# A change to a kernel

A Trainium2 kernel in raw Bass. Each change is traced through the code before it is run; then its result is given, and at the end why.

## The inputs

The reference program's inputs, by name, type and shape:

~~~text
x: float32 [3125, 64]
src: int32 [103125]
dst: int32 [103125]
edge_attr_64: float32 [103125, 64]
edge_attr_9: float32 [103125, 9]
L0_gnn_W_l: float32 [64, 64]
L0_gnn_b_l: float32 [64]
L0_gnn_W_r: float32 [64, 64]
L0_gnn_gamma: float32 [64]
L0_gnn_beta: float32 [64]
L1_gnn_W: float32 [64, 64]
L1_gnn_b: float32 [64]
L2_gnn_Wq: float32 [64, 128]
L2_gnn_Cqk: float32 [64, 9, 128]
L2_gnn_Cv: float32 [64, 9, 128]
L2_gnn_k_w1: float32 [64, 64]
L2_gnn_k_b1: float32 [64]
L2_gnn_k_w2: float32 [64, 128]
L2_gnn_k_b2: float32 [128]
L2_gnn_v_w1: float32 [64, 64]
L2_gnn_v_b1: float32 [64]
L2_gnn_v_w2: float32 [64, 128]
L2_gnn_v_b2: float32 [128]
L2_gnn_W_out: float32 [128, 64]
L2_gnn_W_self: float32 [64, 64]
L2_gnn_gamma: float32 [64]
L2_gnn_beta: float32 [64]
L3_gnn_W_msg: float32 [128, 64]
L3_gnn_b_msg: float32 [64]
L3_gnn_W_upd: float32 [128, 64]
L3_gnn_b_upd: float32 [64]
~~~

## The kernel

This version passes the check below. Parts that the changes do not touch are left out, as marked.

~~~python
from contextlib import ExitStack
import concourse.bass as bass
from concourse import mybir
F32 = mybir.dt.float32
F32R = mybir.dt.float32r
BF16 = mybir.dt.bfloat16
I32 = mybir.dt.int32
ALU = mybir.AluOpType
ACT = mybir.ActivationFunctionType
AX_X = mybir.AxisListType.X
P = 128
D = 64
N = 3125
E = 103125
TG = 4
GE = TG * P
G = 2 * (-(-E // (2 * GE)))
T = G * TG
EP = T * P
NB = 26
NP = NB * P
PADN = 3200
NC = 8
CW = NP // NC
S_SH = 9
KC = 5
H = 8
DH = 16
HD = H * DH
EPS = 1e-5
DST_SCALE = 2.0 ** 113
LOWEST = -1e38
assert PADN + P <= NP and PADN >= N and NC * CW == NP and CW <= 512
class Phase:
    sems = []
    def __init__(self, nc, ctx, name):
        self.nc, self.ctx, self.name = nc, ctx, name
    def sem(self, name):
        handle = self.nc.alloc_semaphore(f"{self.name}_{name}")
        self.sems.append(handle)
        return handle
    def sb(self, name, shape, dt=F32):
        return self.ctx.enter_context(self.nc.sbuf_tensor(f"{self.name}_{name}", shape, dt))
    def ps(self, name, shape):
        return self.ctx.enter_context(self.nc.psum_tensor(f"{self.name}_{name}", shape, F32))
def recycle(nc):
    nc.clear_and_free_semaphores(Phase.sems)
    Phase.sems.clear()
    nc.all_engine_barrier()
def setup(nc, dram, sb):
    with ExitStack() as ctx:
# ... lines 52 to 66 left out
        before = ph.sb("before", [1, 1])
# ... lines 68 to 71 left out
        paths = {name: ph.sb(name, [P, KC, HD]) for name in ("L2_Cqk", "L2_Cv")}
# ... lines 73 to 100 left out
        def _(sp):
            for to, frm in loads:
                sp.dma_start(to, frm).then_inc(loaded, 16)
            sp.wait_ge(scaled_done, 2)
            sp.dma_start(dram["dst_scaled"][1:1 + EP].rearrange("(p t) -> p t", p=P), line_scaled[:]).then_inc(scaled_out, 16)
            sp.dma_start(dram["dst_scaled"][0:1].rearrange("(p t) -> p t", p=1), before[:]).then_inc(scaled_out, 16)
            sp.wait_ge(scaled_out, 32)
# ... lines 108 to 129 left out
        def _(dve):
# ... lines 131 to 135 left out
            for k, name in enumerate(("L2_Cqk", "L2_Cv")):
                dve.tensor_copy(sb[name + "_hi"][:], paths[name][:]).then_inc(split, 1)
                dve.wait_ge(split, k + 1)
                dve.tensor_tensor(sb[name + "_lo"][:], paths[name][:], sb[name + "_hi"][:].bitcast(F32), ALU.subtract)
            dve.tensor_scalar(line_scaled[:], line_cur[:], DST_SCALE, None, ALU.mult).then_inc(scaled_done, 1)
            dve.memset(before[:], -DST_SCALE).then_inc(scaled_done, 1)
            dve.tensor_scalar(tmp_i[:], sb["src_i"][:, 0:T], 7, None, ALU.logical_shift_right).then_inc(step, 1)
# ... lines 143 to 153 left out
            for k in range(2):
                cols = slice(k * half, (k + 1) * half)
                dve.tensor_tensor(sb["dst_local"][:, cols], dst_f[:, cols], base_ps[:, k, 0:half],
                                  ALU.subtract).then_inc(tables_done, 1)
                dve.tensor_scalar(sb["node_of_part"][:, cols], base_ps[:, k, 0:half], sb["iota_col"][:, 0:1],
                                  DST_SCALE, ALU.add, ALU.mult).then_inc(tables_done, 1)
        @block.tensor
        def _(pe):
            pe.wait_ge(step, 2)
            pe.wait_ge(dst_float, 1)
            half = T // 2
            for k in range(2):
                mm = nc.tensor.matmul(base_ps[:, k, 0:half], first_row[:], dst_f[:, k * half:(k + 1) * half],
                                      start=True, stop=True)
            mm.then_inc(base_bcast, 1)
def window_bases(nc, engine, sb, first_tile):
    return nc.values_load_multi_w_load_instructions(
        sb["dst_i"][0:1, bass.ds(first_tile, TG)], engines=[engine], min_val=0, max_val=PADN,
        skip_runtime_bounds_check_because="dst holds node numbers below N, and PADN")[1]
def sum_loop(nc, name, dram_table, sb, acc, counts):
    M = D + 1 if counts else D
    with ExitStack() as ctx:
# ... lines 176 to 197 left out
        @block.scalar
        def _(act):
            def stage(g, n, p, first):
                if not first:
                    act.wait_ge(rows_in[p], 64 * n)
                nc.scalar.copy(idx[p][:], sb["src_i"][:, bass.ds(TG * g, TG)]).then_inc(idx_ready[p], 1)
            for p in range(2):
                stage(p, 0, p, True)
            with act.Fori(1, G // 2) as n:
                for p in range(2):
                    stage(2 * n + p, n, p, False)
# ... lines 209 to 211 left out
            def gather(g, n, p, first):
                pool.wait_ge(idx_ready[p], n + 1)
                if not first:
                    pool.wait_ge(sums_ready, g - 1)
                pool.sem_inc(pool_go, 1)
                for t in range(TG):
                    pool.indirect_dma_start(
                        rows[p][:, t, 0:D], None, dram_table,
                        bass.IndirectOffsetOnAxis(ap=idx[p][:, t:t + 1], axis=0)).then_inc(rows_in[p], 16)
# ... lines 221 to 249 left out
            def add(g, p):
                bases = window_bases(nc, mybir.EngineType.DVE, sb, TG * g)
                for t in range(TG):
                    base = bases[t]
                    if t == 0:
                        dve.wait_ge(sums_ready, g + 1)
                    if not (isinstance(g, int) and g == 0 and t == 0):
                        dve.wait_ge(added, TG * g + t)
                    dve.tensor_tensor(acc[0:M, bass.ds(base, P)], acc[0:M, bass.ds(base, P)], sums[p][0:M, t, :],
                                      ALU.add).then_inc(added, 1)
# ... lines 260 to 301 left out
            def _(sp):
                sp.wait_ge(hist_copied, 1)
                sp.dma_start(dram_deg_of(sb), sb["out_deg"][:]).then_inc(sb["deg_out_sem"], 16)
                sp.wait_ge(sb["deg_out_sem"], 16)
def dram_deg_of(sb):
    return sb["dram_out_deg"].rearrange("(a b) -> a b", a=NB)
def chunks(ps, rows=D):
    return ps[0:rows, :, 0:CW]
def nodes(t, rows=D):
    return t[0:rows, :].rearrange("p (c w) -> p c w", c=NC)
def node_products(nc, ps, terms, rows=D):
    for c in range(NC):
        for k, (w, x) in enumerate(terms):
            mm = nc.tensor.matmul(ps[0:rows, c, 0:CW], w, x[:, c * CW:(c + 1) * CW],
                                  start=(k == 0), stop=(k == len(terms) - 1))
    return mm
def count_reciprocals(nc, sb):
    with ExitStack() as ctx:
# ... lines 320 to 325 left out
        def _(sp):
            sp.dma_start(deg[:], sb["dram_out_deg"].partition_broadcast(D)).then_inc(deg_in, 16)
        @block.tensor
        def _(pe):
            node_products(nc, ps, [(sb["cnt_spread"][:], sb["acc"][0:D + 1, :])]).then_inc(spread, 1)
        @block.vector
        def _(dve):
            dve.wait_ge(spread, 1)
            dve.tensor_scalar(nodes(sb["rec_in"]), chunks(ps), 1.0, None, ALU.max).then_inc(step, 1)
            dve.wait_ge(deg_in, 16)
            dve.tensor_scalar(deg[:], deg[:], 1.0, None, ALU.max).then_inc(step, 1)
            dve.wait_ge(step, 2)
            dve.reciprocal(sb["rec_in"][:], sb["rec_in"][:]).then_inc(rec_done, 1)
            dve.reciprocal(deg[:], deg[:]).then_inc(src_rec, 1)
        @block.scalar
        def _(act):
            act.wait_ge(rec_done, 1)
            nc.scalar.activation(sb["rsqrt_in"][:], sb["rec_in"][:], ACT.Sqrt).then_inc(step, 1)
            act.wait_ge(src_rec, 1)
            nc.scalar.activation(sb["rsqrt_out"][:], deg[:], ACT.Sqrt).then_inc(step, 1)
def node_linear(nc, name, sb, acc, factor, terms, bias, out, relu=False):
    with ExitStack() as ctx:
# ... lines 348 to 353 left out
        def _(dve):
            dve.tensor_tensor(agg[:], acc[0:D, :], factor[:], ALU.mult).then_inc(scaled, 1)
        @block.tensor
        def _(pe):
            pe.wait_ge(scaled, 1)
            node_products(nc, ps, [(w, agg[:] if x is None else x) for w, x in terms]).then_inc(summed, 1)
        @block.scalar
        def _(act):
            act.wait_ge(summed, 1)
            nc.scalar.activation(nodes(out), chunks(ps), ACT.Relu if relu else ACT.Identity,
                                 bias=bias[:, 0:1]).then_inc(done, 1)
def batch_norm(nc, name, sb, h, gamma, beta, relu):
    with ExitStack() as ctx:
# ... lines 367 to 373 left out
        def _(dve):
            dve.tensor_reduce(total, h[:, 0:N], AX_X, ALU.add).then_inc(step, 1)
            dve.wait_ge(step, 1)
            dve.tensor_scalar(mean, total, 1.0 / N, None, ALU.mult).then_inc(step, 1)
            dve.wait_ge(step, 2)
            dve.tensor_scalar(h[:], h[:], mean, None, ALU.subtract).then_inc(step, 1)
            dve.wait_ge(step, 3)
            dve.tensor_tensor(sq[:], h[:, 0:N], h[:, 0:N], ALU.mult).then_inc(step, 1)
            dve.wait_ge(step, 4)
            dve.tensor_reduce(sqsum, sq[:], AX_X, ALU.add).then_inc(step, 1)
            dve.wait_ge(step, 5)
            dve.tensor_scalar(var, sqsum, 1.0 / N, EPS, ALU.mult, ALU.add).then_inc(var_done, 1)
            dve.wait_ge(std_done, 1)
            dve.reciprocal(rstd, std).then_inc(step, 1)
            dve.wait_ge(step, 6)
            dve.tensor_tensor(scale, rstd, gamma[:], ALU.mult).then_inc(affine, 1)
        @block.scalar
        def _(act):
            act.wait_ge(var_done, 1)
            nc.scalar.activation(std, var, ACT.Sqrt).then_inc(std_done, 1)
            act.wait_ge(affine, 1)
            nc.scalar.activation(h[:], h[:], ACT.Relu if relu else ACT.Identity, bias=beta[:, 0:1],
                                 scale=scale).then_inc(std_done, 1)
def add_layer_norm(nc, name, sb, x, h):
    with ExitStack() as ctx:
# ... lines 399 to 405 left out
        def _(dve):
            dve.tensor_tensor(x[:], x[:], h[:], ALU.add).then_inc(sum_done, 1)
            dve.wait_ge(mean_done, 1)
            dve.tensor_tensor(nodes(x), nodes(x), chunks(ps), ALU.subtract).then_inc(step, 1)
            dve.wait_ge(step, 1)
            dve.tensor_tensor(sq[:], x[:], x[:], ALU.mult).then_inc(sq_done, 1)
            dve.wait_ge(var_done, 1)
            dve.tensor_scalar(nodes(sq), chunks(ps), EPS, None, ALU.add).then_inc(step, 1)
            dve.wait_ge(std_done, 1)
            dve.reciprocal(sq[:], sq[:]).then_inc(step, 1)
            dve.wait_ge(step, 3)
            dve.tensor_tensor(x[:], x[:], sq[:], ALU.mult).then_inc(done, 1)
        @block.tensor
        def _(pe):
            pe.wait_ge(sum_done, 1)
            node_products(nc, ps, [(sb["mean_mat"][:], x)]).then_inc(mean_done, 1)
            pe.wait_ge(sq_done, 1)
            node_products(nc, ps, [(sb["mean_mat"][:], sq)]).then_inc(var_done, 1)
        @block.scalar
        def _(act):
            act.wait_ge(step, 2)
            nc.scalar.activation(sq[:], sq[:], ACT.Sqrt).then_inc(std_done, 1)
def write_rows(nc, name, sb, x, terms, width, outs, factor=None, bias=None):
    with ExitStack() as ctx:
# ... lines 430 to 438 left out
        def _(dve):
            if factor is None:
                dve.tensor_copy(xs[:], x[:]).then_inc(scaled, 1)
            else:
                dve.tensor_tensor(xs[:], x[:], factor[:], ALU.mult).then_inc(scaled, 1)
            for r, blocks in enumerate(rounds):
                dve.wait_ge(made, r + 1)
# ... lines 446 to 448 left out
                if bias is None:
                    dve.tensor_copy(dst, src).then_inc(copied, 1)
                else:
                    nc.vector.tensor_copy(dst[:, :, 0:D], src[:, :, 0:D])
                    dve.tensor_tensor(dst[:, :, D:2 * D], src[:, :, D:2 * D],
                                      bias[:].unsqueeze(1).to_broadcast([P, k, D]), ALU.add).then_inc(copied, 1)
        @block.tensor
        def _(pe):
            pe.wait_ge(scaled, 1)
            for r, blocks in enumerate(rounds):
                if r >= 2:
                    pe.wait_ge(copied, r - 1)
                for b in blocks:
                    at = (b - blocks[0]) * width
                    for col, w in terms:
                        o = ps[:, r % 2, at + col:at + col + (D if w is None else w.shape[1])]
                        if w is None:
                            mm = nc.tensor.transpose(o, xs[:, b * P:(b + 1) * P], sb["ident"][0:D, 0:D])
                        else:
                            mm = nc.tensor.matmul(o, xs[:, b * P:(b + 1) * P], w, start=True, stop=True)
                mm.then_inc(made, 1)
        @block.sync
        def _(sp):
            sp.wait_ge(copied, len(rounds))
            n = 0
            for to, col, w in outs:
                full = to.shape[0] // P
                sp.dma_start(to[0:full * P, :].rearrange("(b p) f -> p b f", p=P),
                             rows[:, 0:full, col:col + w]).then_inc(out_sem, 16)
                n += 16
                if to.shape[0] % P:
                    sp.dma_start(to[full * P:, :], rows[0:to.shape[0] % P, full, col:col + w]).then_inc(out_sem, 16)
                    n += 16
            sp.wait_ge(out_sem, n)
def attention_loop(nc, dram, sb):
    with ExitStack() as ctx:
# ... lines 485 to 488 left out
        feat_in = [ph.sem(f"feat_in{p}") for p in two]
        sh_in = [ph.sem(f"sh_in{p}") for p in two]
        dst_in = [ph.sem(f"dst_in{p}") for p in two]
        qwin_in = [ph.sem(f"qwin_in{p}") for p in two]
        xt_ps, hid_ps, q_ps, w_ps, k_ps, v_ps, vt_ps, attn_ps, sum_ps = (
            ph.sem(n) for n in ("xt_ps", "hid_ps", "q_ps", "w_ps", "k_ps", "v_ps", "vt_ps", "attn_ps", "sum_ps"))
        (pick_ready, z_ready, low_ready, ran, topped, shifted, onehot_ready, kw_ready, u_ready, vw_ready,
         dve_set) = (
            ph.sem(n) for n in ("pick_ready", "z_ready", "low_ready", "ran", "topped", "shifted", "onehot_ready",
                                "kw_ready", "u_ready", "vw_ready", "dve_set"))
        xt_sb, hid_sb, w_sb, ex_sb, vt_sb, sum_sb, high_sb = (
            ph.sem(n) for n in ("xt_sb", "hid_sb", "w_sb", "ex_sb", "vt_sb", "sum_sb", "high_sb"))
        masked, vx_ready = ph.sem("masked"), ph.sem("vx_ready")
        added, acc_clear = ph.sem("added"), ph.sem("acc_clear")
        STEPS = 2 + 2 * TG
# ... lines 504 to 506 left out
        feat = [ph.sb(f"feat{p}", [D, GE]) for p in two]
        sh = [ph.sb(f"sh{p}", [P, KC, GE]) for p in two]
        dst = [ph.sb(f"dst{p}", [P, GE + 1]) for p in two]
        qwin = [ph.sb(f"qwin{p}", [P, TG, HD]) for p in two]
        xt = [ph.sb(f"xt{p}", [P, GE]) for p in two]
        z = ph.sb("z", [P, 2, GE])
        z_hi = [ph.sb(f"z_hi{p}", [P, KC, GE], F32R) for p in two]
        z_lo = [ph.sb(f"z_lo{p}", [P, KC - 1, GE], F32R) for p in two]
        hid = [ph.sb(f"hid{p}", [P, GE]) for p in two]
        wk = ph.sb("wk", [P, GE])
# ... lines 517 to 524 left out
        top = ph.sb("top", [P, GE])
        ex = [ph.sb(f"ex{p}", [P, GE + 1]) for p in two]
        zero = ph.sb("zero", [P, 1])
        vt = ph.sb("vt", [P, TG, HD])
        et = ph.sb("et", [P, TG, HD])
        sums = [ph.sb(f"sums{p}", [P, TG, P]) for p in two]
        dens = [ph.sb(f"dens{p}", [P, TG, P]) for p in two]
        b_xt, b_hid_vt, b_q, b_wk_sum, b_wv_den, b_k, b_v, b_attn = (
            ph.ps(n, [P, 512]) for n in ("b_xt", "b_hid_vt", "b_q", "b_wk_sum", "b_wv_den", "b_k", "b_v", "b_attn"))
        block = ctx.enter_context(nc.Block())
        def run_rounds(eng, prepare, body):
            prepare(0, 0, 0)
            body(0, 0, 0, True, True, False)
            body(1, 0, 1, True, True, True)
            body(2, 1, 0, True, True, True)
            body(3, 1, 1, True, True, True)
            with eng.Fori(2, G // 2 - 1) as n:
                for p in two:
                    body(2 * n + p, n, p, True, True, True)
            body(G - 2, G // 2 - 1, 0, True, True, True)
            body(G - 1, G // 2 - 1, 1, False, True, True)
            body(G, G // 2, 0, False, False, True)
        def after(g, n, p):
            return g + 1, n + p, 1 - p
        def is_first(g, k):
            return isinstance(g, int) and g == k
        @block.scalar
        def _(act):
            def stage_idx(g, p):
                nc.scalar.copy(idx[p][:], sb["src_i"][:, bass.ds(TG * g, TG)]).then_inc(idx_ready[p], 1)
            def prepare(g, n, p):
                act.wait_ge(xt_ps, g + 1)
                nc.scalar.copy(xt[p][:], b_xt[:]).then_inc(xt_sb, 1)
                stage_idx(g + 2, p)
                act.wait_ge(hid_ps, g + 1)
                nc.scalar.activation(hid[p][:], b_hid_vt[:], ACT.Relu, bias=sb["L2_b1"][:, 0:1]).then_inc(hid_sb, 1)
                high(g, p, 0)
            def high(g, p, c):
                act.wait_ge(z_ready, KC * g + c + 1)
                nc.scalar.copy(z_hi[p][:, c, :], z[:, c % 2, :]).then_inc(high_sb, 1)
            def body(g, n, p, next, front, back):
                q = 1 - p
                if back:
                    act.wait_ge(shifted, 2 * g)
                    nc.scalar.activation(ex[q][:], ex[q][:], ACT.Exp).then_inc(ex_sb, 1)
                if next:
                    prepare(*after(g, n, p))
                if next:
                    high(g + 1, q, 1)
                if front:
                    act.wait_ge(w_ps, g + 1)
                    if not is_first(g, 0):
                        act.wait_ge(vw_ready, g)
                    nc.scalar.activation(wk[:], b_wk_sum[:], ACT.Identity, bias=sb["L2_k_b2"][:, 0:1]).then_inc(w_sb, 1)
                    nc.scalar.activation(wv[:], b_wv_den[:], ACT.Identity, bias=sb["L2_v_b2"][:, 0:1]).then_inc(w_sb, 1)
                if next:
                    for c in range(2, KC):
                        high(g + 1, q, c)
                if back:
                    act.wait_ge(vt_ps, g)
                    nc.scalar.copy(vt[:], b_hid_vt[:].rearrange("p (t c) -> p t c", t=TG)).then_inc(vt_sb, 1)
                    nc.scalar.copy(et[:], b_wv_den[:].rearrange("p (t c) -> p t c", t=TG)).then_inc(vt_sb, 1)
                    act.wait_ge(sum_ps, g)
                    if not (is_first(g, 1) or is_first(g, 2)):
                        act.wait_ge(added, STEPS * (g - 2))
                    nc.scalar.copy(sums[q][:], b_wk_sum[:].rearrange("p (t c) -> p t c", t=TG)).then_inc(sum_sb, 1)
                    nc.scalar.copy(dens[q][:], b_wv_den[:].rearrange("p (t c) -> p t c", t=TG)).then_inc(sum_sb, 1)
            def first(g, n, p):
                prepare(g, n, p)
                for c in range(1, KC):
                    high(g, p, c)
            stage_idx(0, 0)
            stage_idx(1, 1)
            run_rounds(act, first, body)
        @block.gpsimd
        def _(pool):
            def gather(g, n, p, first):
                pool.wait_ge(idx_ready[p], n + 1)
                if not first:
                    pool.wait_ge(xt_ps, g - 1)
                pool.sem_inc(pool_go, 1)
                for t in range(TG):
                    pool.indirect_dma_start(
                        rows[p][:, t, :], None, dram["x_twice"],
                        bass.IndirectOffsetOnAxis(ap=idx[p][:, t:t + 1], axis=0)).then_inc(rows_in[p], 16)
            def add(g, p):
                bases = window_bases(nc, mybir.EngineType.Pool, sb, TG * g)
                factor = ex[p][:, GE:GE + 1]
                steps = [(sb["acc"], bases[0], 1, factor, ALU.mult), (sb["den"], bases[0], 1, factor, ALU.mult)]
                for t in range(TG):
                    steps.append((sb["acc"], bases[t], P, sums[p][:, t, :], ALU.add))
                    steps.append((sb["den"], bases[t], P, dens[p][:, t, :], ALU.add))
                pool.wait_ge(sum_sb, 2 * (g + 1))
                for k, (acc, base, width, term, op) in enumerate(steps):
                    if k >= 2:
                        pool.wait_ge(added, STEPS * g + k - 1)
                    elif not is_first(g, 0):
                        pool.wait_ge(added, STEPS * g)
                    pool.sem_inc(pool_go, 1)
# ... lines 624 to 627 left out
            def make_mask(g, n, p, first):
                pool.wait_ge(dst_in[p], 16 * (n + 1))
                if not first:
                    pool.wait_ge(topped, g - 1)
                pool.tensor_tensor(mask[p][:, 0:GE], dst[p][:, 0:GE], dst[p][:, 1:GE + 1], ALU.subtract).then_inc(masked, 1)
            def weigh(g, p):
                pool.wait_ge(ex_sb, g + 1)
                pool.wait_ge(vw_ready, g + 1)
                if not is_first(g, 0):
                    pool.wait_ge(vt_ps, g)
                pool.tensor_tensor(vx[:], ex[p][:, 0:GE], vw[p][:], ALU.mult).then_inc(vx_ready, 1)
            for p in two:
                gather(p, 0, p, True)
# ... lines 641 to 665 left out
        def _(sp):
            def load(g, n, p, first):
                edges = bass.ds(g * GE, GE)
                if not first:
                    sp.wait_ge(hid_ps, g - 1)
                sp.dma_start(feat[p][:], dram["edge_feat"][:, edges]).then_inc(feat_in[p], 16)
                bases = window_bases(nc, mybir.EngineType.SP, sb, TG * g)
                if not first:
                    sp.wait_ge(z_ready, KC * (g - 1))
                for k in two:
                    sp.dma_start(sh[p][k * D:(k + 1) * D, :, :], dram["edge_sh"][k::2, edges].partition_broadcast(D)
                                 ).then_inc(sh_in[p], 16)
                if not first:
                    sp.wait_ge(masked, g - 1)
                    sp.wait_ge(pick_ready, g - 1)
                sp.dma_start(dst[p][:], dram["dst_scaled"][bass.ds(g * GE, GE + 1)].partition_broadcast(P)
                             ).then_inc(dst_in[p], 16)
                if not first:
                    sp.wait_ge(q_ps, g - 1)
                for t in range(TG):
                    sp.dma_start(qwin[p][:, t, :], dram["q_rows"][bass.ds(bases[t], P), :]).then_inc(qwin_in[p], 16)
            for p in two:
                load(p, 0, p, True)
            with sp.Fori(1, G // 2) as n:
                for p in two:
                    load(2 * n + p, n, p, False)
        @block.tensor
        def _(pe):
            def prepare(g, n, p):
                pe.wait_ge(rows_in[p], 64 * (n + 1))
                if not is_first(g, 0):
                    pe.wait_ge(xt_sb, g)
                for t in range(TG):
                    mm = nc.tensor.transpose(b_xt[:, t * P:(t + 1) * P], rows[p][:, t, :], sb["ident"][:])
                mm.then_inc(xt_ps, 1)
                if is_first(g, 1) or is_first(g, 2):
                    pe.wait_ge(hid_sb, g)
                pe.wait_ge(feat_in[p], 16 * (n + 1))
                nc.tensor.matmul(b_hid_vt[:], sb["L2_w1"][:], feat[p][:], start=True, stop=True).then_inc(hid_ps, 1)
            def pick_q(g, n, p):
                pe.wait_ge(qwin_in[p], 64 * (n + 1))
                pe.wait_ge(pick_ready, g + 1)
                for t in range(TG):
                    mm = nc.tensor.matmul(b_q[:, t * P:(t + 1) * P], qwin[p][:, t, :], pick[:, t, :],
                                          start=True, stop=True)
                mm.then_inc(q_ps, 1)
            def split_product(bank, name, p):
                hi, lo = sb[name + "_hi"], sb[name + "_lo"]
                for c in range(KC - 1):
                    nc.tensor.matmul(bank[:], hi[:, c, :], z_hi[p][:, c, :], start=(c == 0), stop=False)
                    nc.tensor.matmul(bank[:], lo[:, c, :], z_hi[p][:, c, :], start=False, stop=False)
                    nc.tensor.matmul(bank[:], hi[:, c, :], z_lo[p][:, c, :], start=False, stop=False)
                nc.tensor.matmul(bank[:], hi[:, KC - 1, :], z_hi[p][:, KC - 1, :], start=False, stop=False)
                return nc.tensor.matmul(bank[:], lo[0:D, KC - 1, :], z_hi[p][0:D, KC - 1, :], start=False, stop=True)
            def body(g, n, p, next, front, back):
                q = 1 - p
                if next:
                    prepare(*after(g, n, p))
                if front:
                    pe.wait_ge(hid_sb, g + 1)
                    if back and not is_first(g, 1):
                        pe.wait_ge(sum_sb, 2 * (g - 1))
                        pe.sem_inc(pe_go, 1)
                    nc.tensor.matmul(b_wk_sum[:], sb["L2_w2"][0:D, :], hid[p][0:D, :], start=True, stop=True)
                    nc.tensor.matmul(b_wv_den[:], sb["L2_w2"][D:P, :], hid[p][D:P, :], start=True,
                                     stop=True).then_inc(w_ps, 1)
                    pe.wait_ge(low_ready, KC * (g + 1))
                    split_product(b_k, "L2_Cqk", p).then_inc(k_ps, 1)
                    if back:
                        pe.wait_ge(vw_ready, g)
                    split_product(b_v, "L2_Cv", p).then_inc(v_ps, 1)
                if back:
                    pe.wait_ge(vx_ready, g)
                    if front:
                        pe.wait_ge(w_sb, 2 * (g + 1))
                    if next:
                        pe.wait_ge(hid_sb, g + 2)
                    for t in range(TG):
                        nc.tensor.transpose(b_hid_vt[:, t * P:(t + 1) * P], vx[:, t * P:(t + 1) * P], sb["ident"][:])
                    for t in range(TG):
                        mm = nc.tensor.transpose(b_wv_den[:, t * P:(t + 1) * P], ex[q][:, t * P:(t + 1) * P],
                                                 sb["ident"][:])
                    mm.then_inc(vt_ps, 1)
                if front:
                    pe.wait_ge(u_ready, g + 1)
                    nc.tensor.matmul(b_attn[:], sb["head_sum"][:], u[:], start=True, stop=True).then_inc(attn_ps, 1)
                if next:
                    pick_q(*after(g, n, p))
                if back:
                    pe.wait_ge(vt_sb, 2 * g)
                    pe.wait_ge(onehot_ready, g)
                    for t in range(TG):
                        nc.tensor.matmul(b_wk_sum[:, t * P:(t + 1) * P], vt[:, t, :], onehot[:, t, :],
                                         start=True, stop=True)
                    for t in range(TG):
                        mm = nc.tensor.matmul(b_wv_den[:, t * P:(t + 1) * P], et[:, t, :], onehot[:, t, :],
                                              start=True, stop=True)
                    mm.then_inc(sum_ps, 1)
            def first(g, n, p):
                prepare(g, n, p)
                pick_q(g, n, p)
            run_rounds(pe, first, body)
        @block.vector
        def _(dve):
            dve.memset(run[1][:], LOWEST).then_inc(dve_set, 1)
            dve.memset(mask[0][:, GE:GE + 1], 0.0).then_inc(dve_set, 1)
            dve.memset(mask[1][:, GE:GE + 1], 0.0).then_inc(dve_set, 1)
            dve.memset(zero[:], 0.0).then_inc(dve_set, 1)
            def backward(t, n):
                a = t[:]
                return bass.AP(a.tensor, a.offset + n - 1, [list(a.ap[0]), [-1, GE]])
            def make_pick(g, n, p):
                dve.wait_ge(dst_in[p], 16 * (n + 1))
                dve.tensor_tensor(pick[:], dst[p][:, 1:GE + 1].rearrange("p (t e) -> p t e", t=TG),
                                  sb["node_of_part"][:, bass.ds(TG * g, TG)].unsqueeze(2).to_broadcast([P, TG, P]),
                                  ALU.is_equal).then_inc(pick_ready, 1)
            def split_z(g, n, p):
                dve.wait_ge(sh_in[p], 32 * (n + 1))
                dve.wait_ge(xt_sb, g + 1)
                def low(c):
                    dve.wait_ge(high_sb, KC * g + c + 1)
                    if c < KC - 1:
                        dve.tensor_tensor(z_lo[p][:, c, :], z[:, c % 2, :], z_hi[p][:, c, :].bitcast(F32),
                                          ALU.subtract).then_inc(low_ready, 1)
                    else:
                        dve.tensor_tensor(z_hi[p][D:P, c, :], z[D:P, c % 2, :], z_hi[p][D:P, c, :].bitcast(F32),
                                          ALU.subtract).then_inc(low_ready, 1)
                def make(c):
                    if c >= 2:
                        dve.wait_ge(low_ready, KC * g + c - 1)
                    elif not is_first(g, 0):
                        dve.wait_ge(low_ready, KC * g)
                    dve.tensor_tensor(z[:, c % 2, :], xt[p][:], sh[p][:, c, :], ALU.mult).then_inc(z_ready, 1)
                for stage, c in ((make, 0), (make, 1), (low, 0), (low, 1), (make, 2), (make, 3), (low, 2), (make, 4),
                                 (low, 3), (low, 4)):
                    stage(c)
            def maxima(g, n, p):
                q = 1 - p
                dve.wait_ge(attn_ps, g + 1)
                dve.wait_ge(masked, g + 1)
                dve.tensor_tensor_scan(run[p][:], mask[p][:, 0:GE], b_attn[:], run[q][:, GE - 1:GE],
                                       ALU.add, ALU.max).then_inc(ran, 1)
                dve.wait_ge(ran, g + 1)
                dve.tensor_tensor_scan(backward(top, GE), backward(mask[p], GE + 1), backward(run[p], GE), LOWEST,
                                       ALU.add, ALU.max).then_inc(topped, 1)
                dve.wait_ge(topped, g + 1)
                if not (is_first(g, 0) or is_first(g, 1)):
                    dve.wait_ge(added, STEPS * (g - 1))
                dve.tensor_tensor(ex[p][:, 0:GE], b_attn[:], top[:], ALU.subtract).then_inc(shifted, 1)
                dve.scalar_tensor_tensor(out=ex[p][:, GE:GE + 1], in0=run[q][:, GE - 1:GE], scalar=top[:, 0:1],
                                         in1=zero[:], op0=ALU.subtract, op1=ALU.min).then_inc(shifted, 1)
            def body(g, n, p, next, front, back):
                q = 1 - p
                if back:
                    if not is_first(g, 1):
                        dve.wait_ge(sum_ps, g - 1)
                    dve.tensor_tensor(onehot[:], sb["iota_row"][:].unsqueeze(1).to_broadcast([P, TG, P]),
                                      sb["dst_local"][:, bass.ds(TG * g - TG, TG)].unsqueeze(2).to_broadcast([P, TG, P]),
                                      ALU.is_equal).then_inc(onehot_ready, 1)
                if next:
                    split_z(*after(g, n, p))
                if front:
                    dve.wait_ge(k_ps, g + 1)
                    dve.wait_ge(w_sb, 2 * (g + 1))
                    dve.tensor_tensor(u[:], b_k[:], wk[:], ALU.mult).then_inc(kw_ready, 1)
                    dve.wait_ge(q_ps, g + 1)
                    dve.wait_ge(kw_ready, g + 1)
                    dve.tensor_tensor(u[:], b_q[:], u[:], ALU.mult).then_inc(u_ready, 1)
                if next:
                    make_pick(*after(g, n, p))
                if front:
                    dve.wait_ge(v_ps, g + 1)
                    dve.tensor_tensor(vw[p][:], b_v[:], wv[:], ALU.mult).then_inc(vw_ready, 1)
                    maxima(g, n, p)
            def first(g, n, p):
                make_pick(g, n, p)
                split_z(g, n, p)
            dve.wait_ge(dve_set, 4)
            run_rounds(dve, first, body)
def attention_out(nc, sb, h):
    with ExitStack() as ctx:
        ph = Phase(nc, ctx, "attn_out")
        step, scaled, summed = (ph.sem(n) for n in ("step", "scaled", "summed"))
        ps = ph.ps("ps", [P, NC, 512])
        block = ctx.enter_context(nc.Block())
        @block.vector
        def _(dve):
            dve.tensor_scalar(sb["den"][:], sb["den"][:], 1e-16, None, ALU.add).then_inc(step, 1)
            dve.wait_ge(step, 1)
            dve.reciprocal(sb["den"][:], sb["den"][:]).then_inc(step, 1)
            dve.wait_ge(step, 2)
            dve.tensor_tensor(sb["acc"][:], sb["acc"][:], sb["den"][:], ALU.mult).then_inc(scaled, 1)
            dve.wait_ge(summed, 1)
            dve.tensor_copy(nodes(h), chunks(ps))
        @block.tensor
        def _(pe):
            pe.wait_ge(scaled, 1)
            node_products(nc, ps, [(sb["L2_W_self"][:], sb["x_t"]), (sb["L2_W_out"][:], sb["acc"])]).then_inc(summed, 1)
def message_loop(nc, dram, sb):
    with ExitStack() as ctx:
# ... lines 866 to 885 left out
        @block.scalar
        def _(act):
            def stage(g, p):
                nc.scalar.copy(idx[p][:], sb["src_i"][:, bass.ds(TG * g, TG)]).then_inc(idx_ready[p], 1)
            def relu(g, p, first):
                act.wait_ge(pre_ready, g + 1)
                if not first:
                    act.wait_ge(sums_ready, g - 1)
                nc.scalar.activation(msg[p][:], pre[p][:], ACT.Relu).then_inc(msg_ready, 1)
            for p in two:
                stage(p, p)
            for p in two:
                relu(p, p, True)
                stage(p + 2, p)
            with act.Fori(1, G // 2 - 1) as n:
                for p in two:
                    relu(2 * n + p, p, False)
                    stage(2 * n + p + 2, p)
            for p in two:
                relu(G - 2 + p, p, False)
        @block.gpsimd
        def _(pool):
            def gather(g, n, p, first):
                pool.wait_ge(idx_ready[p], n + 1)
                if not first:
                    pool.wait_ge(pre_ready, g - 1)
                pool.sem_inc(pool_go, 1)
                for t in range(TG):
                    pool.indirect_dma_start(
                        rows[p][:, t, :], None, dram["a_rows"],
                        bass.IndirectOffsetOnAxis(ap=idx[p][:, t:t + 1], axis=0)).then_inc(rows_in[p], 16)
# ... lines 917 to 922 left out
        def _(sp):
            def load(g, p, first):
                if not first:
                    sp.wait_ge(pick_ready, g - 1)
                sp.dma_start(dst[p][:].rearrange("p t e -> p (t e)"),
                             dram["dst_scaled"][bass.ds(g * GE + 1, GE)].partition_broadcast(P)).then_inc(dst_in[p], 16)
                if not first:
                    sp.wait_ge(picked, g - 1)
                bases = window_bases(nc, mybir.EngineType.SP, sb, TG * g)
                for t in range(TG):
                    sp.dma_start(bwin[p][:, t, :], dram["b_rows"][bass.ds(bases[t], P), :]).then_inc(bwin_in[p], 16)
# ... lines 934 to 939 left out
        def _(pe):
            def choose(g, n, p, first):
                pe.wait_ge(bwin_in[p], 64 * (n + 1))
                pe.wait_ge(pick_ready, g + 1)
                if not first:
                    pe.wait_ge(pre_ready, g - 1)
                for t in range(TG):
                    mm = nc.tensor.matmul(at_dst[p][:, t * D:(t + 1) * D], pick[p][:, t, :], bwin[p][:, t, :],
                                          start=True, stop=True)
                mm.then_inc(picked, 1)
            def total(g, p, first):
                pe.wait_ge(msg_ready, g + 1)
                pe.wait_ge(onehot_ready, g + 1)
                if not first:
                    pe.wait_ge(added, TG * (g - 1))
                for t in range(TG):
                    mm = nc.tensor.matmul(sums[p][0:D, t, :], msg[p][:, t, :], onehot[p][:, t, :], start=True, stop=True)
                mm.then_inc(sums_ready, 1)
# ... lines 958 to 969 left out
        def _(dve):
            def build(g, n, p, first):
                dve.wait_ge(dst_in[p], 16 * (n + 1))
                if not first:
                    dve.wait_ge(sums_ready, g - 1)
                dve.tensor_tensor(pick[p][:], dst[p][:],
                                  sb["node_of_part"][:, bass.ds(TG * g, TG)].unsqueeze(2).to_broadcast([P, TG, P]),
                                  ALU.is_equal).then_inc(pick_ready, 1)
                dve.tensor_tensor(onehot[p][:], sb["iota_row"][:].unsqueeze(1).to_broadcast([P, TG, P]),
                                  sb["dst_local"][:, bass.ds(TG * g, TG)].unsqueeze(2).to_broadcast([P, TG, P]),
                                  ALU.is_equal).then_inc(onehot_ready, 1)
            def join(g, n, p, first):
                dve.wait_ge(rows_in[p], 64 * (n + 1))
                dve.wait_ge(picked, g + 1)
                if not first:
                    dve.wait_ge(msg_ready, g - 1)
                dve.tensor_tensor(pre[p][:], rows[p][:], at_dst[p][:, 0:TG * D].rearrange("p (t d) -> p t d", t=TG),
                                  ALU.add).then_inc(pre_ready, 1)
            def add(g, p):
                bases = window_bases(nc, mybir.EngineType.DVE, sb, TG * g)
                for t in range(TG):
                    base = bases[t]
                    if t == 0:
                        dve.wait_ge(sums_ready, g + 1)
                    if not (isinstance(g, int) and g == 0 and t == 0):
                        dve.wait_ge(added, TG * g + t)
                    cols = bass.ds(base, P)
                    dve.tensor_tensor(sb["acc"][0:D, cols], sb["acc"][0:D, cols], sums[p][0:D, t, :],
                                      ALU.add).then_inc(added, 1)
# ... lines 999 to 1015 left out
def program(nc, dram, out):
    Phase.sems.clear()
    with ExitStack() as ctx:
        sb = {}
        def table(name, shape, dt=F32):
            sb[name] = ctx.enter_context(nc.sbuf_tensor(name, shape, dt))
# ... lines 1022 to 1042 left out
        for name in ("L2_Cqk_hi", "L2_Cqk_lo", "L2_Cv_hi", "L2_Cv_lo"):
            table(name, [P, KC, HD], F32R)
        table("L3_W_msg", [D, 2 * D])
        table("L3_b_msg", [P, D])
# ... lines 1047 to 1051 left out
        sb["deg_out_sem"] = ctx.enter_context(nc.semaphore("deg_out"))
        def scratch(name, shape):
            dram[name] = nc.dram_tensor(name, shape, F32, kind="Internal").ap()
# ... lines 1055 to 1062 left out
        with ExitStack() as early:
            for name in ("src_hi", "src_lo"):
                sb[name] = early.enter_context(nc.sbuf_tensor(name, [P, T], F32))
            setup(nc, dram, sb)
            for name in ("h", "rsqrt_in", "rsqrt_out"):
                sb[name] = early.enter_context(nc.sbuf_tensor(name, [D, NP], F32))
# ... lines 1069 to 1082 left out
        sb["h"] = ctx.enter_context(nc.sbuf_tensor("h_late", [D, NP], F32))
# ... lines 1084 to 1093 left out
def kernel(**inputs):
# ... lines 1095 to 1119 left out
    dram = {k: nc.dram_tensor("in_" + k, v.shape, mybir.dt.from_np(v.dtype), kind="ExternalInput").ap()
            for k, v in arrays.items()}
    out = nc.dram_tensor("out", (N, D), F32, kind="ExternalOutput").ap()
# ... lines 1123 to 1126 left out
~~~

## The check

Each version is built for the chip and then run in the instruction-level simulator with its race detector on. The run must end, and the outputs must be finite and agree with the reference within bounds. A version can fail by a data race, a semaphore race, a deadlock, NaN or inf, wrong values, a read of memory that it has not written, or a refusal by the build. The simulator fills memory that was never written with NaN and refuses most reads of bytes that still belong to an earlier tile. The race detector takes semaphore waits and drains, with what follows from them, as order. Queue order serves between TensorE's matmuls and transposes, except in the row-tile case below; on another engine it does not order a compute instruction's write after an earlier compute instruction's read, whatever the distance. It also counts as data races, when nothing orders them, two engines on one PSUM bank and 32-partition quadrant, reads included; two matmuls from different row tiles of one tiling mode into one bank and quadrant; and two Pool instructions in which different Q7 cores both read or both write the same 16 partitions, the cores being counted from each operand's start partition. A wait on an engine's compute instruction covers its earlier compute instructions. Most reads of SBUF or PSUM bytes last written under another tensor's name are refused, padding included.

## Change 1, to the kernel above

~~~diff
--- before.py
+++ after.py
@@ -558,32 +558,32 @@
                 stage_idx(g + 2, p)
                 act.wait_ge(hid_ps, g + 1)
                 nc.scalar.activation(hid[p][:], b_hid_vt[:], ACT.Relu, bias=sb["L2_b1"][:, 0:1]).then_inc(hid_sb, 1)
-                high(g, p, 0)
+                for c in range(3):
+                    high(g, p, c)
             def high(g, p, c):
                 act.wait_ge(z_ready, KC * g + c + 1)
                 nc.scalar.copy(z_hi[p][:, c, :], z[:, c % 2, :]).then_inc(high_sb, 1)
             def body(g, n, p, next, front, back):
                 q = 1 - p
-                if back:
-                    act.wait_ge(shifted, 2 * g)
-                    nc.scalar.activation(ex[q][:], ex[q][:], ACT.Exp).then_inc(ex_sb, 1)
-                if next:
-                    prepare(*after(g, n, p))
-                if next:
-                    high(g + 1, q, 1)
                 if front:
+                    high(g, p, 4)
                     act.wait_ge(w_ps, g + 1)
                     if not is_first(g, 0):
                         act.wait_ge(vw_ready, g)
                     nc.scalar.activation(wk[:], b_wk_sum[:], ACT.Identity, bias=sb["L2_k_b2"][:, 0:1]).then_inc(w_sb, 1)
                     nc.scalar.activation(wv[:], b_wv_den[:], ACT.Identity, bias=sb["L2_v_b2"][:, 0:1]).then_inc(w_sb, 1)
                 if next:
-                    for c in range(2, KC):
-                        high(g + 1, q, c)
+                    prepare(*after(g, n, p))
                 if back:
                     act.wait_ge(vt_ps, g)
                     nc.scalar.copy(vt[:], b_hid_vt[:].rearrange("p (t c) -> p t c", t=TG)).then_inc(vt_sb, 1)
                     nc.scalar.copy(et[:], b_wv_den[:].rearrange("p (t c) -> p t c", t=TG)).then_inc(vt_sb, 1)
+                if next:
+                    high(g + 1, q, 3)
+                if front:
+                    act.wait_ge(shifted, 2 * g + 2)
+                    nc.scalar.activation(ex[p][:], ex[p][:], ACT.Exp).then_inc(ex_sb, 1)
+                if back:
                     act.wait_ge(sum_ps, g)
                     if not (is_first(g, 1) or is_first(g, 2)):
                         act.wait_ge(added, STEPS * (g - 2))
@@ -591,8 +591,7 @@
                     nc.scalar.copy(dens[q][:], b_wv_den[:].rearrange("p (t c) -> p t c", t=TG)).then_inc(sum_sb, 1)
             def first(g, n, p):
                 prepare(g, n, p)
-                for c in range(1, KC):
-                    high(g, p, c)
+                high(g, p, 3)
             stage_idx(0, 0)
             stage_idx(1, 1)
             run_rounds(act, first, body)
@@ -698,8 +697,6 @@
                 for t in range(TG):
                     mm = nc.tensor.transpose(b_xt[:, t * P:(t + 1) * P], rows[p][:, t, :], sb["ident"][:])
                 mm.then_inc(xt_ps, 1)
-                if is_first(g, 1) or is_first(g, 2):
-                    pe.wait_ge(hid_sb, g)
                 pe.wait_ge(feat_in[p], 16 * (n + 1))
                 nc.tensor.matmul(b_hid_vt[:], sb["L2_w1"][:], feat[p][:], start=True, stop=True).then_inc(hid_ps, 1)
             def pick_q(g, n, p):
@@ -709,19 +706,22 @@
                     mm = nc.tensor.matmul(b_q[:, t * P:(t + 1) * P], qwin[p][:, t, :], pick[:, t, :],
                                           start=True, stop=True)
                 mm.then_inc(q_ps, 1)
-            def split_product(bank, name, p):
+            def split_product(bank, name, g, p, waits):
                 hi, lo = sb[name + "_hi"], sb[name + "_lo"]
                 for c in range(KC - 1):
+                    if waits:
+                        pe.wait_ge(low_ready, KC * g + c + 1)
                     nc.tensor.matmul(bank[:], hi[:, c, :], z_hi[p][:, c, :], start=(c == 0), stop=False)
                     nc.tensor.matmul(bank[:], lo[:, c, :], z_hi[p][:, c, :], start=False, stop=False)
                     nc.tensor.matmul(bank[:], hi[:, c, :], z_lo[p][:, c, :], start=False, stop=False)
+                if waits:
+                    pe.wait_ge(low_ready, KC * (g + 1))
                 nc.tensor.matmul(bank[:], hi[:, KC - 1, :], z_hi[p][:, KC - 1, :], start=False, stop=False)
                 return nc.tensor.matmul(bank[:], lo[0:D, KC - 1, :], z_hi[p][0:D, KC - 1, :], start=False, stop=True)
             def body(g, n, p, next, front, back):
                 q = 1 - p
-                if next:
-                    prepare(*after(g, n, p))
                 if front:
+                    split_product(b_k, "L2_Cqk", g, p, True).then_inc(k_ps, 1)
                     pe.wait_ge(hid_sb, g + 1)
                     if back and not is_first(g, 1):
                         pe.wait_ge(sum_sb, 2 * (g - 1))
@@ -729,11 +729,12 @@
                     nc.tensor.matmul(b_wk_sum[:], sb["L2_w2"][0:D, :], hid[p][0:D, :], start=True, stop=True)
                     nc.tensor.matmul(b_wv_den[:], sb["L2_w2"][D:P, :], hid[p][D:P, :], start=True,
                                      stop=True).then_inc(w_ps, 1)
-                    pe.wait_ge(low_ready, KC * (g + 1))
-                    split_product(b_k, "L2_Cqk", p).then_inc(k_ps, 1)
+                if next:
+                    prepare(*after(g, n, p))
+                if front:
                     if back:
                         pe.wait_ge(vw_ready, g)
-                    split_product(b_v, "L2_Cv", p).then_inc(v_ps, 1)
+                    split_product(b_v, "L2_Cv", g, p, False).then_inc(v_ps, 1)
                 if back:
                     pe.wait_ge(vx_ready, g)
                     if front:
@@ -776,29 +777,41 @@
                 return bass.AP(a.tensor, a.offset + n - 1, [list(a.ap[0]), [-1, GE]])
             def make_pick(g, n, p):
                 dve.wait_ge(dst_in[p], 16 * (n + 1))
+                if not is_first(g, 0):
+                    dve.wait_ge(q_ps, g)
                 dve.tensor_tensor(pick[:], dst[p][:, 1:GE + 1].rearrange("p (t e) -> p t e", t=TG),
                                   sb["node_of_part"][:, bass.ds(TG * g, TG)].unsqueeze(2).to_broadcast([P, TG, P]),
                                   ALU.is_equal).then_inc(pick_ready, 1)
-            def split_z(g, n, p):
-                dve.wait_ge(sh_in[p], 32 * (n + 1))
-                dve.wait_ge(xt_sb, g + 1)
-                def low(c):
-                    dve.wait_ge(high_sb, KC * g + c + 1)
-                    if c < KC - 1:
-                        dve.tensor_tensor(z_lo[p][:, c, :], z[:, c % 2, :], z_hi[p][:, c, :].bitcast(F32),
-                                          ALU.subtract).then_inc(low_ready, 1)
-                    else:
-                        dve.tensor_tensor(z_hi[p][D:P, c, :], z[D:P, c % 2, :], z_hi[p][D:P, c, :].bitcast(F32),
-                                          ALU.subtract).then_inc(low_ready, 1)
-                def make(c):
-                    if c >= 2:
-                        dve.wait_ge(low_ready, KC * g + c - 1)
-                    elif not is_first(g, 0):
-                        dve.wait_ge(low_ready, KC * g)
-                    dve.tensor_tensor(z[:, c % 2, :], xt[p][:], sh[p][:, c, :], ALU.mult).then_inc(z_ready, 1)
-                for stage, c in ((make, 0), (make, 1), (low, 0), (low, 1), (make, 2), (make, 3), (low, 2), (make, 4),
-                                 (low, 3), (low, 4)):
-                    stage(c)
+            def make(g, n, p, c):
+                if c == 0:
+                    dve.wait_ge(sh_in[p], 32 * (n + 1))
+                    dve.wait_ge(xt_sb, g + 1)
+                if c >= 2:
+                    dve.wait_ge(low_ready, KC * g + c - 1)
+                elif not is_first(g, 0):
+                    dve.wait_ge(low_ready, KC * g)
+                dve.tensor_tensor(z[:, c % 2, :], xt[p][:], sh[p][:, c, :], ALU.mult).then_inc(z_ready, 1)
+            def low(g, n, p, c):
+                dve.wait_ge(high_sb, KC * g + c + 1)
+                if c < KC - 1:
+                    dve.tensor_tensor(z_lo[p][:, c, :], z[:, c % 2, :], z_hi[p][:, c, :].bitcast(F32),
+                                      ALU.subtract).then_inc(low_ready, 1)
+                else:
+                    dve.tensor_tensor(z_hi[p][D:P, c, :], z[D:P, c % 2, :], z_hi[p][D:P, c, :].bitcast(F32),
+                                      ALU.subtract).then_inc(low_ready, 1)
+            def split_begin(*group):
+                make(*group, 0)
+                make(*group, 1)
+                low(*group, 0)
+                low(*group, 1)
+                make(*group, 2)
+            def split_go_on(*group):
+                make(*group, 3)
+                low(*group, 2)
+            def split_end(*group):
+                make(*group, 4)
+                low(*group, 3)
+                low(*group, 4)
             def maxima(g, n, p):
                 q = 1 - p
                 dve.wait_ge(attn_ps, g + 1)
@@ -815,31 +828,37 @@
                 dve.scalar_tensor_tensor(out=ex[p][:, GE:GE + 1], in0=run[q][:, GE - 1:GE], scalar=top[:, 0:1],
                                          in1=zero[:], op0=ALU.subtract, op1=ALU.min).then_inc(shifted, 1)
             def body(g, n, p, next, front, back):
-                q = 1 - p
+                if front:
+                    split_end(g, n, p)
+                if next:
+                    make_pick(*after(g, n, p))
                 if back:
                     if not is_first(g, 1):
                         dve.wait_ge(sum_ps, g - 1)
                     dve.tensor_tensor(onehot[:], sb["iota_row"][:].unsqueeze(1).to_broadcast([P, TG, P]),
                                       sb["dst_local"][:, bass.ds(TG * g - TG, TG)].unsqueeze(2).to_broadcast([P, TG, P]),
                                       ALU.is_equal).then_inc(onehot_ready, 1)
-                if next:
-                    split_z(*after(g, n, p))
                 if front:
                     dve.wait_ge(k_ps, g + 1)
-                    dve.wait_ge(w_sb, 2 * (g + 1))
+                    dve.wait_ge(w_sb, 2 * g + 1)
                     dve.tensor_tensor(u[:], b_k[:], wk[:], ALU.mult).then_inc(kw_ready, 1)
                     dve.wait_ge(q_ps, g + 1)
                     dve.wait_ge(kw_ready, g + 1)
                     dve.tensor_tensor(u[:], b_q[:], u[:], ALU.mult).then_inc(u_ready, 1)
                 if next:
-                    make_pick(*after(g, n, p))
+                    split_begin(*after(g, n, p))
                 if front:
                     dve.wait_ge(v_ps, g + 1)
+                    dve.wait_ge(w_sb, 2 * g + 2)
                     dve.tensor_tensor(vw[p][:], b_v[:], wv[:], ALU.mult).then_inc(vw_ready, 1)
+                if next:
+                    split_go_on(*after(g, n, p))
+                if front:
                     maxima(g, n, p)
             def first(g, n, p):
                 make_pick(g, n, p)
-                split_z(g, n, p)
+                split_begin(g, n, p)
+                split_go_on(g, n, p)
             dve.wait_ge(dve_set, 4)
             run_rounds(dve, first, body)
 def attention_out(nc, sb, h):
~~~

### Trace

1. The hunks, in order.
 - ScalarE: `prepare` copies `z_hi` chunks 0 to 2. `body` starts with `high(g, p, 4)`. `prepare` moves after `wk`/`wv`. `high(g + 1, q, 3)` follows `et`. Exp of group g moves into body g, ahead of the `sums`/`dens` copies. `first` does chunks 0 to 3.
 - TensorE: the `hid_sb` wait for g = 1, 2 is removed. `split_product` gains per-chunk `low_ready` waits, `b_k` comes first, and `prepare` follows `w_ps`.
 - VectorE: `make_pick` gains a `q_ps` wait. `split_z` is cut into begin, go_on and end. `u` waits for `w_sb` 2g+1 and `vw` for 2g+2.

2. `z`, two slots: is one overwritten early? The makes run 0,1 | 2 | 3 | 4 and the lows 0,1 | 2 | 3,4. For g=0, make 2 waits `low_ready` 1, make 3 waits 2 and make 4 waits 3. Low c waited `high_sb`, so ScalarE's read of the slot is also done. Make 0 of group 1 waits `low_ready` 5. The counts keep chunk order, and `dve.wait_ge(low_ready, KC * g + c - 1)` closes it.

3. `z_hi[q]` for g+1 is written in ScalarE's body g, while group g-1 last fed `b_v` from that buffer. ScalarE has passed `act.wait_ge(vw_ready, g)`, and `vw` of g-1 waited `v_ps` g. At g=0 the buffer is fresh. `z_lo[q]`: VectorE waited `v_ps` g in body g-1. `xt[q]`: ScalarE's `high(g-1, 4)` waited `z_ready` 5g, which covers the last make that read it. All three are ordered.

4. `b_hid_vt` without the removed wait: `prepare(1)` sits in body 0 after `pe.wait_ge(hid_sb, g + 1)`, value 1, and `prepare(2)` follows value 2. The earlier `vt` read is covered by `vt_sb` 2(g-1) in the previous body. The moved position replaces the removed wait.

5. `b_wv_den` in body 1: with `u` waiting only `w_sb` 1, is `wv` of group 0 still being read? TensorE waits `hid_sb` 2. ScalarE now issues `wv` before `prepare(1)`, and a wait on a compute instruction covers that engine's earlier compute instructions. Ordered. From body 2, `sum_sb` 2(g-1) precedes the bank's first write.

6. Other banks. `b_k` of g is written after `u_ready` g from the previous body. `b_v` follows `vw_ready` g. `b_q` for g+1 follows `u_ready` g+1. `b_attn` follows `vx_ready` g, which leads through `ex_sb` g to `shifted` 2g. That chain also orders `run` and `top` between successive scans. `pick` gets `dve.wait_ge(q_ps, g)`, called with g+1, so `pick_q(g)` has finished. `onehot` keeps its `sum_ps` wait. The two K=64 row tiles target `b_wk_sum` and `b_wv_den`, different banks.

7. Deadlock? In body g, TensorE's `b_k` needs `low_ready` 5g+5, hence `high(g,4)`, at ScalarE's head. `w_ps`, then `wk`, `wv`, then `prepare(g+1)` on both engines. VectorE's `u` needs `k_ps`, `wk` and `q_ps`, all available, and then begins g+1. `high` 2 waits make 2, which needs only low 0. ScalarE's `vt_ps` g needs `vx_ready` g, from the exp of g-1 already done in body g-1. Exp g needs `maxima(g)`, which needs `attn_ps` g+1, after `vt_ps` g on TensorE; ScalarE has `vt`/`et` before exp, and nothing before `attn` waits for exp g. `pe.wait_ge(vt_sb, 2 * g)` is met before exp. No cycle on the printed engines. Pool's call order is left out.

8. Exp used to follow the previous body's `dens` copy; now it precedes the copy of its own body. Which wait relied on that? In bodies 2 to G-1, TensorE waits `sum_sb` 2(g-1) explicitly, but only under `if front`. The last body is `body(G, G // 2, 0, False, False, True)`: front and next are False, so the waits on `sum_sb`, `w_sb` and `hid_sb` all vanish. Only `pe.wait_ge(vx_ready, g)` stands before the transposes of `ex[q]` into `b_wv_den`.

9. In body G-1 TensorE left the sums of group G-2 in `b_wv_den` (`sum_ps` G-1), and ScalarE reads them by `nc.scalar.copy(dens[q][:], b_wv_den[:]...)`, `sum_sb` 2(G-1). Does `vx_ready` G cover that copy? `weigh(G-1)` waits `ex_sb` G, `vw_ready` G and `vt_ps` G-1. Before the change, exp of G-1 ran at the head of ScalarE's body G, after this copy, so `ex_sb` G covered it. Now exp of G-1 runs in body G-1 before `act.wait_ge(sum_ps, g)`, so `ex_sb` G says nothing of the copy. `vw_ready` G reaches only `w_sb` 2G, earlier still, and `vt_ps` G-1 is earlier again.

10. One other path is possible: Pool's `add(G-2)` waits `sum_sb` 2(G-1). If Pool issued it before `weigh(G-1)`, `vx` would carry that order. The calling lines are left out. The double `sums`/`dens` buffers, reused under `added` two groups back, fit a Pool that weighs the next group before adding the last, which gives no cover; this is only an indication.

11. `b_hid_vt` in body G: its last read was `vt` of body G-1, waited by `vt_sb`, and no `prepare` wrote it since body G-2's. `b_wk_sum` there is written after `vt_sb` 2G, behind the copies. Only the transposes into `b_wv_den` are exposed.

12. Forecast: the steady rounds are ordered and no cycle is seen. The drain round loses the order between ScalarE's last-but-one `dens` read and TensorE's transposes into the same bank, unless Pool's left-out order supplies it. The Trainium skill's PSUM page says such accesses by two engines to one bank and quadrant collide. A data race is the likeliest failure; if it passes, it is `add`'s `sum_sb` wait, ahead of `weigh`, that closes it.

Verdict before the run: it fails with a data race (chance of passing: 45 in 100).

### Result

The version failed with a data race.

~~~text
PsumBankConflict: PSUM bank conflict (core 0): PE WRITE(attn_b_wv_den) and the earlier Activation READ(attn_b_wv_den) both use PSUM bank 4, partitions 0-31, and nothing orders them: the earlier instruction is Activation instruction #3440 and engine PE is only synchronized with Activation instructions through #3438.
Prior Instruction I-1870 : ACT TensorCopy out=[dt.float32@attn_dens0_set:[[512, 128], [1, 512]]] in=[dt.float32@attn_b_wv_den_set:[[512, 128], [1, 512]]]  update:S[attn_sum_sb]++1
Current Instruction I-3300 :  PE Matmult out=[dt.float32@attn_b_wv_den_set:[[512, 128], [1, 128]]] in=[dt.float32@ident_set:[[128, 128], [1, 128]], dt.float32@attn_ex1_set:[[513, 128], [1, 128]]] start_tensor_calc=True stop_tensor_calc=True is_transpose=True tile_size=(128, 128) tile_position=(0, 0) 
~~~

## Trying a fix

Steps 8 and 9 found this. I-1870, Activation #3440 on `sum_sb`, is the last-but-one `dens` copy; I-3300 is the first `ex[q]` transpose into `b_wv_den` in `body(G, ...)`, synchronized only through #3438. The drain round needs the `sum_sb` 2(G-1) wait before those transposes.

~~~diff
--- before.py
+++ after.py
@@ -740,4 +740,6 @@
                     if front:
                         pe.wait_ge(w_sb, 2 * (g + 1))
+                    else:
+                        pe.wait_ge(sum_sb, 2 * (g - 1))
                     if next:
                         pe.wait_ge(hid_sb, g + 2)
~~~

In body G the wait covers both copies of body G-1, so the bank is free. Those copies need `sum_ps` G-1, already issued by TensorE, and an older `added` count, so no cycle appears. The next `sum_sb` increment follows `sum_ps` G and thus the wait. Other banks were recounted as ordered. The remaining risk is a fault that the first stop hid, likely one involving Pool's left-out lines. Chance of passing: 86 in 100.

The patched version passed the check.

The pass confirms that the `sum_sb` wait closes the fault; the patched version was not run on a chip. That the `added` count behind those copies arrives rests on Pool calls that are left out; only the pass bears it out. It cures, by real order in body G alone, and the Exp stays where the change put it. The wait also holds the `vx` transposes into `b_hid_vt`, which do not need it, so that overlap is given up. By the code, it could stand between the two transpose loops instead. That placement was not run.

## Why change 1 failed

The deciding rule is in the check and on the Trainium skill's PSUM page: two engines on one bank and quadrant, reads included, must be ordered. Before the change the Exp was issued after the copy, so `ex_sb` G, passed on through `weigh`, covered it. That page describes an unarbitrated collision with wrong data, so a chip is exposed if timing overlaps them (not run).

The trace in hindsight. Steps 8 and 9 decided it, with the right cause. Step 5's "From body 2, `sum_sb` 2(g-1) precedes the bank's first write" is false for body G, where no such wait stood; step 8 corrects it. Step 7's "make 2, which needs only low 0" is false: VectorE issues make 2 behind low 1, so `high` 1 must also be done, which `prepare` does before `high` 2; no cycle follows. Step 9's "`vt_ps` G-1 is earlier again" is false: the transposes of body G-1 wait `w_sb` 2G, so `vt_ps` G-1 reaches the same ScalarE point as `vw_ready` G; that still lies before the copy, so the conclusion holds. Step 10 rested on left-out Pool calls; the message settles that they gave TensorE no order past #3438.

To carry over. When an instruction is moved earlier on its engine's queue, list each access that was ordered only because a later wait on that instruction covered it, and check the last pipeline body, where the waits under `if front` and `if next` are gone.
